# Cross-attention with log-ratio scores, gelu MLP and 8-bit feed-forward layer

A Trainium2 kernel in raw Bass, and a series of changes to it. Each change is traced through the code, then its result is given.

The rows are cut into NC chunks of G = 4 tiles, so a chunk is C = 512 columns, and most working buffers hold two chunks, chosen by `k.buf`. Each of the four compute engines runs its own program of `phase1`, `phase2` and `phase3` through `run_steps`, where `at(lag)` names the chunk a given number of steps behind, so the stages of several chunks overlap. `phase1` normalises x, forms tanh features and value projections; `phase2` forms attention scores, exponentials and the weighted sum; `phase3` runs the MLP, further normalisations and the 8-bit layer. Counting semaphores order the engines, one increment per chunk for most of them. Storage is shared: `diff_c` is `q_c`, the weights `W1_raw` and `W1u` sit in `LN_c`, and the PSUM banks change role from phase to phase.

## The inputs

The reference program's inputs, by name, type and shape:

~~~text
x: float32 [128, 64, 128]
ctx_1024: float32 [128, 64, 128]
L0_xattn_W_diff: float32 [128, 128]
L0_xattn_b_diff: float32 [128]
L0_xattn_ln_g: float32 [128]
L0_xattn_ln_b: float32 [128]
L0_xattn_W1: float32 [512, 128]
L0_xattn_b1: float32 [512]
L0_xattn_W2: float32 [128, 512]
L0_xattn_b2: float32 [128]
L0_ffn_weight: float32 [128, 128]
L0_ffn_bias: float32 [128]
~~~

## The kernel

This version passes the check below.

~~~python
from contextlib import ExitStack
import concourse.bass as bass
from concourse import mybir
F32 = mybir.dt.float32
F32R = mybir.dt.float32r
BF16 = mybir.dt.bfloat16
F16 = mybir.dt.float16
F8 = mybir.dt.float8e4
ALU = mybir.AluOpType
ACT = mybir.ActivationFunctionType
AX = mybir.AxisListType
P = 128
LN_EPS = 1e-5
PROB_EPS = 1e-8
TANH_GAIN, TANH_SHIFT = 0.499, 0.5
E4M3FN_MAX = 448.0
E4M3_SAFE = 128.0
class Chunk:
    def __init__(self, half, odd, lag, chunks):
        self.n = 2 * half + (odd - lag)
        self.pair = half + (odd - lag) // 2
        self.buf = (odd - lag) % 2
        self.live = not isinstance(half, int) or 0 <= self.n < chunks
def wait(eng, sem, count):
    if isinstance(count, int) and count <= 0:
        return
    eng.wait_ge(sem, count)
def is_chunk(k, n):
    return isinstance(k.n, int) and k.n == n
def run_steps(eng, chunks, last_lag, step):
    first = (last_lag + 3) // 2
    for n in range(2 * first):
        step(lambda lag, n=n: Chunk(n // 2, n % 2, lag, chunks))
    with eng.Fori(first, chunks // 2) as half:
        for odd in range(2):
            step(lambda lag, odd=odd: Chunk(half, odd, lag, chunks))
    for n in range(chunks, chunks + last_lag):
        step(lambda lag, n=n: Chunk(n // 2, n % 2, lag, chunks))
def xattn_ffn_kernel(nc, x, ctx_in, W_diff, b_diff, ln_g, ln_b, W1, b1, W2, b2, Wf, bf, out):
    B, S, D = x.shape
    HID = W1.shape[0]
    HB = HID // P
    assert D == P and 2 * S == P
    T = B * S // P
    G = 4
    C = G * D
    NC = T // G
    EPW = 256
    x_d = x.rearrange("b s d -> (b s) d").rearrange("(c t p) d -> c p t d", t=G, p=P)
    ctx_d = ctx_in.rearrange("b s d -> (b s) d").rearrange("(c t p) d -> c p t d", t=G, p=P)
    out_d = out.rearrange("b s d -> (b s) d").rearrange("(c t p) d -> c p t d", t=G, p=P)
    with ExitStack() as ctx:
        def sb(name, shape, dt=F32):
            return ctx.enter_context(nc.sbuf_tensor(name, shape, dt))
        def sem(name):
            return ctx.enter_context(nc.semaphore(name))
        bank = [ctx.enter_context(nc.psum_tensor(f"bank{i}", [P, 512], F32)) for i in range(8)]
        X = sb("X", [P, T * D])
        TQK = sb("TQK", [P, 2 * T * D])
        TQ = TQK[:, 0:T * D]
        TK = TQK[:, T * D:2 * T * D]
        F = sb("F", [P, T * D])
        PV = sb("PV", [P, T * (D + 1)])
        SUM = sb("SUM", [P, 2 * T])
        SUMQ, SUMK = SUM[:, 0:T], SUM[:, T:2 * T]
        NORM = sb("NORM", [P, 2 * T])
        RNORM = sb("RNORM", [P, 2 * T])
        GAINQ = sb("GAINQ", [P, T])
        GAINK = sb("GAINK", [P, T])
        HALFK = sb("HALFK", [P, T])
        SHIFT = sb("SHIFT", [P, T])
        NRATIO = sb("NRATIO", [P, T])
        LRATIO = sb("LRATIO", [P, T])
        VARF = sb("VARF", [P, T])
        RSTDF = sb("RSTDF", [P, T])
        ident = sb("ident", [P, P])
        half_c = sb("half_c", [P, 1])
        pow_c = sb("pow_c", [P, G])
        eps_c = sb("eps_c", [P, G])
        WdT = sb("WdT", [P, D])
        W1h = sb("W1h", [P, HID], F32R)
        W1l = sb("W1l", [P, HID], F32R)
        b1c = sb("b1c", [P, HB])
        b1_raw = sb("b1_raw", [P, HB])
        W2T = sb("W2T", [P, HB * D])
        Wf_raw = sb("Wf_raw", [P, D])
        Wf8 = sb("Wf8", [P, D], F8)
        WfT = sb("WfT", [P, D], BF16)
        ident8 = sb("ident8", [P, P], F8)
        rows = sb("rows", [P, 5 * D])
        bd_r, b2_r, g_r, b_r, bf_r = (rows[:, i * D:(i + 1) * D] for i in range(5))
        row_mean = sb("row_mean", [P, 1])
        g_col = sb("g_col", [P, 1])
        b_col = sb("b_col", [P, 1])
        LN_c = sb("LN_c", [P, 4 * C])
        ctx_c = LN_c[:, 0:2 * C]
        q_c = sb("q_c", [P, 2 * C])
        vT_c = sb("vT_c", [P, 2 * C])
        diff_c, dT_c = q_c, vT_c
        lT_c = sb("lT_c", [P, 2 * C])
        E_c = sb("E_c", [P, 2 * C])
        hTh = sb("hTh", [P, 2 * C], F32R)
        hTl = sb("hTl", [P, 2 * C], F32R)
        xstat = sb("xstat", [P, 2 * G * 6])
        xmv = sb("xmv", [P, 2 * G * 2])
        xgap = sb("xgap", [P, 2 * G])
        xvar = sb("xvar", [P, 2 * G])
        xrstd = sb("xrstd", [P, 2 * G])
        nrden = sb("nrden", [P, 2 * G])
        sso = sb("sso", [P, 2 * G])
        ovar = sb("ovar", [P, 2 * G])
        orstd = sb("orstd", [P, 2 * G])
        hid_c = TQ[:, 0:2 * HB * C]
        h_c = q_c
        x1_c = vT_c
        xq_c = ctx_c[:, 0:C // 2].bitcast(F8)
        xqT_c = ctx_c[:, C:2 * C].bitcast(BF16)
        r16_c = LN_c[:, 2 * C:3 * C].bitcast(F16)
        Wd_raw = E_c[:, 0:D]
        W1_raw, W1u = LN_c[:, 2 * C:2 * C + HB * D], LN_c[:, 3 * C:3 * C + HID]
        W2_raw, W1g = lT_c[:, 0:HID], lT_c[:, C:C + HID]
        wq = [SUM[:, :], NORM[:, :], RNORM[:, :]]
        centre = E_c[:, D:2 * D]
        VT_B, P_B = (bank[0], bank[7]), (bank[1], bank[2])
        D_B, L_B, S_B, EP_B = bank[2], bank[3], (bank[4], bank[7]), ((bank[5], bank[6]), (bank[0], bank[1]))
        M1_B, M2_B, HT_B, XQ_B, FF_B = (bank[0], bank[1]), (bank[2], bank[3]), bank[4], bank[5], bank[6]
        def chunk(t, k, width=C):
            return t[:, bass.ds(k.n * width, width)] if not isinstance(k.n, int) else t[:, k.n * width:(k.n + 1) * width]
        def buf(t, k, width=C):
            return t[:, k.buf * width:(k.buf + 1) * width]
        def tile(t, k, i):
            return t[:, k.buf * C + i * D:k.buf * C + (i + 1) * D]
        def tanh_both(k):
            sides = TQK[:, :].rearrange("p (s c) -> p s c", s=2)
            at = k.n * C
            return sides[:, :, bass.ds(at, C)] if not isinstance(at, int) else sides[:, :, at:at + C]
        def ln_tile(side, k, i):
            at = (2 * k.buf + side) * C + i * D
            return LN_c[:, at:at + D]
        def tiles(ap):
            return ap.rearrange("p (t d) -> p t d", d=D)
        def per_tile(t, k, i=0, n=G):
            at = k.n * G + i
            return t[:, bass.ds(at, n)] if not isinstance(at, int) else t[:, at:at + n]
        def all_tile(t, k, i, width=D, stride=D):
            at = (k.n * G + i) * stride
            return t[:, bass.ds(at, width)] if not isinstance(at, int) else t[:, at:at + width]
        def over_tiles(row):
            return row.unsqueeze(1).broadcast_to([P, G, D])
        def over_features(col):
            return col.unsqueeze(2).broadcast_to([P, G, D])
        def pv_chunk(k):
            w = D + 1
            at = k.n * G * w
            ap = PV[:, bass.ds(at, G * w)] if not isinstance(at, int) else PV[:, at:at + G * w]
            return ap.rearrange("p (t w) -> p t w", w=w)[:, :, 0:D]
        wd_in, bd_in, bd_ready, rows_in, w_in, wf_in, consts = sem("wd_in"), sem("bd_in"), sem("bd_ready"), sem("rows_in"), sem("w_in"), sem("wf_in"), sem("consts")
        rows_ready, wd_ps, wd_sb, w_ps, w_sb = (
            sem("rows_ready"), sem("wd_ps"), sem("wd_sb"), sem("w_ps"), sem("w_sb"))
        b1_ps, w_done, wf_step, wf_q, wf_ps, wf_sb, fb_ready, e_zero = (
            sem("b1_ps"), sem("w_done"), sem("wf_step"), sem("wf_q"), sem("wf_ps"), sem("wf_sb"),
            sem("fb_ready"), sem("e_zero"))
        x_in = [sem(f"x_in{i}") for i in range(2)]
        ctx_sem = [sem(f"ctx_in{i}") for i in range(2)]
        x_bn, x_halves, x_terms = sem("x_bn"), sem("x_halves"), sem("x_terms")
        x_var, x_rstd, xb_ready = sem("x_var"), sem("x_rstd"), sem("xb_ready")
        q_ready, qb_ready, pq_ready = sem("q_ready"), sem("qb_ready"), sem("pq_ready")
        tanh_k, tanh_q = sem("tanh_k"), sem("tanh_q")
        vT_ps, vT_sb, P_ps, P_sb = sem("vT_ps"), sem("vT_sb"), sem("P_ps"), sem("P_sb")
        k_norms, lratio = sem("k_norms"), sem("lratio")
        kscaled = sem("kscaled")
        kpart, ln_ready, diff_ready, lr_ready = sem("kpart"), sem("ln_ready"), sem("diff_ready"), sem("lr_ready")
        dT_ps, dT_sb, lT_ps, lT_sb = sem("dT_ps"), sem("dT_sb"), sem("lT_ps"), sem("lT_sb")
        s_ps, e_ready, ep_ps, rden, f_ready = sem("s_ps"), sem("e_ready"), sem("ep_ps"), sem("rden"), sem("f_ready")
        fvar_ready = sem("fvar_ready")
        h_ready, hT_ps, hi_ready, lo_ready = sem("h_ready"), sem("hT_ps"), sem("hi_ready"), sem("lo_ready")
        m1_ps, gelu_ready, m2_ps, o_ready = sem("m1_ps"), sem("gelu_ready"), sem("m2_ps"), sem("o_ready")
        fln_ready, frstd, ovar_ready, oeps_ready, orstd_ready = (
            sem("fln_ready"), sem("frstd"), sem("ovar_ready"), sem("oeps_ready"), sem("orstd_ready"))
        xn_ready, x1_ready, x1_bn, x1_halves, x1_terms, x1_var, x1_rstd = (
            sem("xn_ready"), sem("x1_ready"), sem("x1_bn"), sem("x1_halves"), sem("x1_terms"), sem("x1_var"),
            sem("x1_rstd"))
        x1b_ready, xq_ready, xqT_ps, xqT_sb, ff_ps, r16_ready, y_ready = (
            sem("x1b_ready"), sem("xq_ready"), sem("xqT_ps"), sem("xqT_sb"), sem("ff_ps"), sem("r16_ready"),
            sem("y_ready"))
        stored = sem("stored")
        row_step = sem("row_step")
        q_norms, shift_ready, nratio_ready, b1_ready = (
            sem("q_norms"), sem("shift_ready"), sem("nratio_ready"), sem("b1_ready"))
        CONSTS = 8
        K_NORM_STEPS = 3
        EARLY = NC - 2
        block = ctx.enter_context(nc.Block())
        @block.sync
        def _(sp):
            def load(k):
                wait(sp, x_var, k.n - 1)
                sp.dma_start(tiles(chunk(X, k)), x_d[k.n]).then_inc(x_in[k.buf], 16)
                wait(sp, tanh_k, k.n - 1)
                wait(sp, vT_ps, k.n - 1)
                sp.dma_start(tiles(buf(ctx_c, k)), ctx_d[k.n]).then_inc(ctx_sem[k.buf], 16)
            for n in range(2):
                load(Chunk(0, n, 0, NC))
            sp.dma_start(W1_raw.rearrange("p (j d) -> p j d", d=D),
                         W1.rearrange("(j p) d -> p j d", p=P)).then_inc(w_in, 16)
            sp.dma_start(W2_raw, W2).then_inc(w_in, 16)
            sp.dma_start(g_col[:, :], ln_g.unsqueeze(1), allow_slow_non_contiguous=True).then_inc(w_in, 16)
            sp.dma_start(b_col[:, :], ln_b.unsqueeze(1), allow_slow_non_contiguous=True).then_inc(w_in, 16)
            sp.dma_start(b1_raw[:, :], b1.rearrange("(j p) -> p j", p=P),
                         allow_slow_non_contiguous=True).then_inc(w_in, 16)
            for n in range(2, 4):
                load(Chunk(n // 2, n % 2, 0, NC))
            for row, vec in ((b2_r, b2), (g_r, ln_g), (b_r, ln_b), (bf_r, bf)):
                sp.dma_start(row, vec.unsqueeze(0).broadcast_to([P, D])).then_inc(rows_in, 16)
            sp.dma_start(Wf_raw[:, :], Wf).then_inc(wf_in, 16)
            with sp.Fori(2, NC // 2) as half:
                for odd in range(2):
                    load(Chunk(half, odd, 0, NC))
            def store(k):
                wait(sp, y_ready, k.n + 1)
                sp.dma_start(out_d[k.n], tiles(chunk(F, k))).then_inc(stored, 16)
            with sp.Fori(0, NC // 2) as half:
                for odd in range(2):
                    store(Chunk(half, odd, 0, NC))
            sp.wait_ge(stored, 16 * NC)
        @block.gpsimd
        def _(pool):
            pool.memset(ident[:, :], 0.0).then_inc(consts, 1)
            pool.wait_ge(consts, 1)
            pool.affine_select(out=ident[:, :], in_=ident[:, :], compare_op=ALU.not_equal, fill=1.0,
                               base=0, pattern=[[-1, P]], channel_multiplier=1).then_inc(consts, 1)
            pool.memset(pow_c[:, :], -0.5).then_inc(consts, 1)
            pool.wait_ge(consts, 3)
            pool.tensor_scalar(centre, ident[:, :], -1.0 / D, None, ALU.add).then_inc(consts, 1)
            pool.memset(eps_c[:, :], LN_EPS).then_inc(consts, 1)
            pool.tensor_copy(ident8[:, :], ident[:, :], saturate=False).then_inc(consts, 1)
            pool.memset(half_c[:, :], TANH_SHIFT).then_inc(consts, 1)
            pool.memset(PV[:, :].rearrange("p (t w) -> p t w", w=D + 1)[:, :, D:D + 1], -1.0).then_inc(consts, 1)
            def phase1(at):
                k = at(0)
                if k.live:
                    pool.wait_ge(x_var, k.n + 1)
                    wait(pool, q_ready, k.n - 1)
                    pool.tensor_tensor(buf(xrstd, k, G), buf(xvar, k, G), pow_c[:, :], ALU.pow).then_inc(x_rstd, 1)
                k = at(1)
                if k.live:
                    pool.wait_ge(q_ready, k.n + 1)
                    pool.tensor_tensor(tiles(chunk(F, k)), tiles(buf(q_c, k)), over_tiles(bd_r),
                                       ALU.add).then_inc(qb_ready, 1)
                if is_chunk(k, 2):
                    pool.wait_ge(w_ps, 1)
                    pool.memset(E_c[:, :], 0.0).then_inc(e_zero, 1)
                    pool.wait_ge(w_sb, 1)
                    pool.tensor_tensor(W1l[:, :], W1g, W1h[:, :].bitcast(F32), ALU.subtract).then_inc(w_done, 1)
            pool.wait_ge(bd_ready, 1)
            run_steps(pool, NC, 1, phase1)
            def phase2(at):
                k = at(0)
                if k.live:
                    wait(pool, dT_ps, k.n - 1)
                    if is_chunk(k, 1):
                        pool.wait_ge(tanh_q, NC)
                    pool.tensor_tensor(tiles(buf(diff_c, k)), tiles(chunk(TK, k)),
                                       over_features(per_tile(GAINK, k)), ALU.mult).then_inc(kscaled, 1)
                    pool.wait_ge(kscaled, k.n + 1)
                    if is_chunk(k, 0):
                        pool.wait_ge(shift_ready, 1)
                    pool.tensor_tensor(tiles(buf(diff_c, k)), tiles(buf(diff_c, k)),
                                       over_features(per_tile(SHIFT, k)), ALU.add).then_inc(kpart, 1)
                    pool.tensor_tensor(tiles(chunk(X, k)), tiles(chunk(X, k)), over_tiles(b_r),
                                       ALU.add).then_inc(xb_ready, 1)
            pool.wait_ge(k_norms, K_NORM_STEPS)
            pool.wait_ge(tanh_q, NC - 1)
            run_steps(pool, NC, 0, phase2)
            n = [0]
            def link(ins):
                n[0] += 1
                ins.then_inc(wf_step, 1)
                pool.wait_ge(wf_step, n[0])
            pool.wait_ge(wf_in, 16)
            link(pool.tensor_scalar(wq[0], Wf_raw[:, :], E4M3FN_MAX, -E4M3FN_MAX, ALU.min, ALU.max))
            link(pool.tensor_scalar(wq[1], wq[0], E4M3_SAFE, -E4M3_SAFE, ALU.min, ALU.max))
            link(pool.tensor_copy(Wf8[:, :], wq[1], saturate=False))
            link(pool.tensor_copy(wq[1], Wf8[:, :]))
            link(pool.tensor_scalar(wq[2], wq[0], 0.5, None, ALU.mult))
            link(pool.tensor_copy(Wf8[:, :], wq[2], saturate=False))
            link(pool.tensor_copy(wq[2], Wf8[:, :]))
            link(pool.tensor_scalar(wq[2], wq[2], 2.0, None, ALU.mult))
            link(pool.tensor_tensor(wq[0], wq[0], wq[0], ALU.mult))
            link(pool.tensor_scalar(wq[0], wq[0], E4M3_SAFE * E4M3_SAFE, None, ALU.is_gt))
            link(pool.tensor_tensor(wq[2], wq[2], wq[1], ALU.subtract))
            link(pool.tensor_tensor(wq[2], wq[2], wq[0], ALU.mult))
            pool.tensor_tensor(wq[1], wq[1], wq[2], ALU.add).then_inc(wf_q, 1)
            def phase3(at):
                k = at(2)
                if k.live:
                    pool.wait_ge(ovar_ready, k.n + 1)
                    wait(pool, xn_ready, k.n - 1)
                    pool.tensor_tensor(buf(ovar, k, G), buf(sso, k, G), eps_c[:, :], ALU.add).then_inc(oeps_ready, 1)
                    pool.wait_ge(oeps_ready, k.n + 1)
                    pool.tensor_tensor(buf(orstd, k, G), buf(ovar, k, G), pow_c[:, :], ALU.pow).then_inc(orstd_ready, 1)
                k = at(6)
                if k.live:
                    pool.wait_ge(r16_ready, k.n + 1)
                    pool.wait_ge(x1b_ready, k.n + 1)
                    pool.tensor_tensor(chunk(F, k), buf(r16_c, k), chunk(F, k), ALU.add).then_inc(y_ready, 1)
                k = at(4)
                if k.live:
                    pool.wait_ge(x1_ready, k.n + 1)
                    pool.tensor_tensor(tiles(chunk(F, k)), tiles(buf(x1_c, k)), over_tiles(bf_r),
                                       ALU.add).then_inc(x1b_ready, 1)
                k = at(0)
                if k.live:
                    pool.wait_ge(h_ready, k.n + 1)
                    pool.tensor_tensor(tiles(chunk(F, k)), tiles(chunk(F, k)), over_tiles(b2_r),
                                       ALU.add).then_inc(fb_ready, 1)
                k = at(3)
                if k.live:
                    pool.wait_ge(x1_var, k.n + 1)
                    wait(pool, xq_ready, k.n - 1)
                    pool.tensor_tensor(buf(xrstd, k, G), buf(xvar, k, G), pow_c[:, :], ALU.pow).then_inc(x1_rstd, 1)
            pool.wait_ge(rows_ready, 1)
            run_steps(pool, NC, 6, phase3)
        @block.scalar
        def _(act):
            act.dma_start(Wd_raw, W_diff).then_inc(wd_in, 16)
            act.dma_start(bd_r, b_diff.unsqueeze(0).broadcast_to([P, D])).then_inc(bd_in, 16)
            act.wait_ge(wd_ps, 1)
            act.activation(WdT[:, :], bank[6][:, 0:D], ACT.Copy).then_inc(wd_sb, 1)
            def phase1(at):
                k = at(0)
                if k.live:
                    act.wait_ge(ctx_sem[k.buf], 16 * (k.pair + 1))
                    for i in range(G):
                        last = act.activation(all_tile(TK, k, i), tile(ctx_c, k, i), ACT.Tanh,
                                              accum_out=per_tile(SUMK, k, i, 1))
                    last.then_inc(tanh_k, 1)
                    act.wait_ge(vT_ps, k.n + 1)
                    wait(act, P_ps, k.n - 1)
                    act.activation(buf(vT_c, k), VT_B[k.buf][:, :], ACT.Copy).then_inc(vT_sb, 1)
                k = at(1)
                if k.live:
                    act.wait_ge(P_ps, k.n + 1)
                    if is_chunk(k, 0):
                        act.wait_ge(consts, CONSTS)
                    act.activation(pv_chunk(k), tiles(P_B[k.buf][:, :]), ACT.Copy).then_inc(P_sb, 1)
                k = at(2)
                if k.live:
                    act.wait_ge(q_ready, k.n + 1)
                    for i in range(G):
                        last = act.activation(all_tile(TQ, k, i), tile(q_c, k, i), ACT.Tanh,
                                              accum_out=per_tile(SUMQ, k, i, 1))
                    last.then_inc(tanh_q, 1)
                if is_chunk(k, 0):
                    act.wait_ge(w_ps, 1)
                    act.wait_ge(w_in, 16 * 5)
                    act.activation(W1u, bank[3][:, :], ACT.Copy)
                    act.activation(W1g, bank[3][:, :], ACT.Identity, scale=g_col[:, 0:1])
                    act.activation(W1h[:, :], bank[3][:, :], ACT.Identity, scale=g_col[:, 0:1])
                    act.activation(W2T[:, :], bank[4][:, :], ACT.Copy).then_inc(w_sb, 1)
            run_steps(act, NC, 2, phase1)
            act.preload_act_table_set("natural_log_exp_and_others")
            def f_rstd(start, end):
                cols = slice(start * G, end * G)
                act.wait_ge(fvar_ready, end)
                act.activation(VARF[:, cols], VARF[:, cols], ACT.Ln, bias=eps_c[:, 0:1]).then_inc(fln_ready, 1)
                act.wait_ge(fln_ready, 1 if start == 0 else 2)
                act.activation(RSTDF[:, cols], VARF[:, cols], ACT.Exp, scale=-0.5).then_inc(frstd, 1)
            def phase2(at):
                k = at(0)
                if k.live:
                    wait(act, lr_ready, k.n - 1)
                    wait(act, lT_ps, k.n - 1)
                    act.activation(LN_c[:, k.buf * 2 * C:(k.buf + 1) * 2 * C].rearrange("p (s c) -> p s c", s=2),
                                   tanh_both(k), ACT.Ln, bias=half_c[:, 0:1], scale=TANH_GAIN).then_inc(ln_ready, 1)
                if is_chunk(k, 0):
                    act.wait_ge(nratio_ready, 1)
                    act.activation(LRATIO[:, :], NRATIO[:, :], ACT.Ln).then_inc(lratio, 1)
                k = at(2)
                if k.live:
                    act.wait_ge(s_ps, k.n + 1)
                    wait(act, ep_ps, k.n - 1)
                    for h in range(2):
                        rows_h = slice(h * S, (h + 1) * S)
                        last = act.activation(tiles(buf(E_c, k))[rows_h, :, rows_h],
                                              tiles(S_B[k.buf][:, :])[rows_h, :, rows_h],
                                              ACT.Exp, scale=-float(D) ** -0.5)
                    last.then_inc(e_ready, 1)
                k = at(1)
                if k.live:
                    wait(act, s_ps, k.n - 1)
                    act.wait_ge(dT_ps, k.n + 1)
                    act.activation(buf(dT_c, k), D_B[:, :], ACT.Copy).then_inc(dT_sb, 1)
                    act.wait_ge(lT_ps, k.n + 1)
                    act.activation(buf(lT_c, k), L_B[:, :], ACT.Copy).then_inc(lT_sb, 1)
                k = at(3)
                if k.live:
                    act.wait_ge(f_ready, k.n + 1)
                    for i in range(G):
                        last = act.activation(all_tile(TK, k, i), all_tile(F, k, i), ACT.Square,
                                              scale=float(D) ** -0.5, accum_out=per_tile(VARF, k, i, 1))
                    last.then_inc(fvar_ready, 1)
                if is_chunk(k, EARLY - 1):
                    f_rstd(0, EARLY)
            act.wait_ge(w_done, 1)
            act.wait_ge(b1_ready, 1)
            act.wait_ge(e_zero, 1)
            run_steps(act, NC, 3, phase2)
            f_rstd(EARLY, NC)
            act.preload_act_table_set("gelu_and_others")
            act.wait_ge(wf_ps, 1)
            act.activation(WfT[:, :], bank[7][:, 0:D], ACT.Copy).then_inc(wf_sb, 1)
            def phase3(at):
                h, m, o, q = at(0), at(1), at(2), at(5)
                def gelu(j):
                    if m.live:
                        act.wait_ge(m1_ps, HB * m.n + (j + 1))
                        if j == 0:
                            wait(act, m2_ps, m.n - 1)
                        act.activation(buf(hid_c, m, HB * C)[:, j * C:(j + 1) * C], M1_B[j % 2][:, :], ACT.Gelu,
                                       bias=b1c[:, j:j + 1]).then_inc(gelu_ready, 1)
                gelu(0)
                gelu(1)
                if h.live:
                    act.wait_ge(hT_ps, h.n + 1)
                    wait(act, m1_ps, HB * (h.n - 1))
                    act.activation(buf(hTh, h), HT_B[:, :], ACT.Copy).then_inc(hi_ready, 1)
                if o.live:
                    act.wait_ge(o_ready, o.n + 1)
                    wait(act, oeps_ready, o.n - 1)
                    for i in range(G):
                        last = act.activation(all_tile(TK, o, i), all_tile(F, o, i), ACT.Square,
                                              scale=float(D) ** -0.5,
                                              accum_out=sso[:, o.buf * G + i:o.buf * G + i + 1])
                    last.then_inc(ovar_ready, 1)
                gelu(2)
                gelu(3)
                if q.live:
                    act.wait_ge(xqT_ps, q.n + 1)
                    wait(act, ff_ps, q.n - 1)
                    act.activation(buf(xqT_c, q), XQ_B[:, :], ACT.Copy).then_inc(xqT_sb, 1)
                    act.wait_ge(ff_ps, q.n + 1)
                    wait(act, y_ready, q.n - 1)
                    act.activation(buf(r16_c, q), FF_B[:, :], ACT.Copy).then_inc(r16_ready, 1)
            run_steps(act, NC, 5, phase3)
        @block.vector
        def _(dve):
            def centre_row(row, steps_before):
                n = steps_before
                dve.tensor_reduce(row_mean[:, :], row, AX.X, ALU.add).then_inc(row_step, 1)
                dve.wait_ge(row_step, n + 1)
                dve.tensor_scalar(row_mean[:, :], row_mean[:, :], 1.0 / D, None, ALU.mult).then_inc(row_step, 1)
                dve.wait_ge(row_step, n + 2)
                return dve.tensor_scalar(row, row, row_mean[:, :], None, ALU.subtract)
            dve.wait_ge(bd_in, 16)
            centre_row(bd_r, 0).then_inc(bd_ready, 1)
            def stats_terms(k, taken, halves):
                st = xstat[:, k.buf * G * 6:(k.buf + 1) * G * 6].rearrange("p (t s) -> p t s", s=6)
                mv = xmv[:, k.buf * G * 2:(k.buf + 1) * G * 2].rearrange("p (t s) -> p t s", s=2)
                gap = buf(xgap, k, G)
                dve.wait_ge(taken, k.n + 1)
                dve.tensor_tensor(mv, st[:, :, 1:3], st[:, :, 4:6], ALU.add)
                dve.tensor_tensor(gap, st[:, :, 1], st[:, :, 4], ALU.subtract).then_inc(halves, 1)
            def stats_halves(k, halves, terms):
                mv = xmv[:, k.buf * G * 2:(k.buf + 1) * G * 2].rearrange("p (t s) -> p t s", s=2)
                gap = buf(xgap, k, G)
                dve.wait_ge(halves, k.n + 1)
                dve.scalar_tensor_tensor(out=gap, in0=gap, scalar=0.25, in1=gap, op0=ALU.mult, op1=ALU.mult)
                dve.tensor_scalar(mv[:, :, 1], mv[:, :, 1], 1.0 / D, LN_EPS, ALU.mult, ALU.add)
                dve.tensor_scalar(mv[:, :, 0], mv[:, :, 0], 0.5, None, ALU.mult).then_inc(terms, 1)
            def stats_var(k, terms, done):
                mv = xmv[:, k.buf * G * 2:(k.buf + 1) * G * 2].rearrange("p (t s) -> p t s", s=2)
                dve.wait_ge(terms, k.n + 1)
                dve.tensor_tensor(buf(xvar, k, G), buf(xgap, k, G), mv[:, :, 1], ALU.add).then_inc(done, 1)
            def k_side_norms():
                dve.wait_ge(tanh_k, NC)
                dve.tensor_scalar(NORM[:, T:2 * T], SUMK, TANH_GAIN, TANH_SHIFT * D + PROB_EPS,
                                  ALU.mult, ALU.add).then_inc(k_norms, 1)
                dve.wait_ge(k_norms, 1)
                dve.reciprocal(RNORM[:, T:2 * T], NORM[:, T:2 * T]).then_inc(k_norms, 1)
                dve.wait_ge(k_norms, 2)
                dve.tensor_scalar(GAINK[:, :], RNORM[:, T:2 * T], -TANH_GAIN, None, ALU.mult)
                dve.tensor_scalar(HALFK[:, :], RNORM[:, T:2 * T], TANH_SHIFT, None, ALU.mult).then_inc(k_norms, 1)
            def phase1(at):
                s, q, r = at(0), at(1), at(3)
                if s.live:
                    dve.wait_ge(x_in[s.buf], 16 * (s.pair + 1))
                    for i in range(G):
                        last = dve.bn_stats(xstat[:, (s.buf * G + i) * 6:(s.buf * G + i + 1) * 6], all_tile(X, s, i))
                    last.then_inc(x_bn, 1)
                if r.live:
                    dve.wait_ge(qb_ready, r.n + 1)
                    dve.wait_ge(P_sb, r.n + 1)
                    dve.tensor_tensor(tiles(chunk(F, r)), tiles(chunk(F, r)), pv_chunk(r), ALU.add).then_inc(pq_ready, 1)
                if is_chunk(r, 0):
                    dve.wait_ge(b1_ps, 1)
                    dve.tensor_tensor(b1c[:, :], bank[5][:, 0:HB], b1_raw[:, :], ALU.add).then_inc(b1_ready, 1)
                if is_chunk(r, NC - 2):
                    k_side_norms()
                if s.live:
                    wait(dve, q_ready, s.n - 1)
                    stats_terms(s, x_bn, x_halves)
                    stats_halves(s, x_halves, x_terms)
                    stats_var(s, x_terms, x_var)
                if q.live:
                    dve.wait_ge(x_rstd, q.n + 1)
                    wait(dve, tanh_q, q.n - 1)
                    wait(dve, qb_ready, q.n - 1)
                    for i in range(G):
                        m = (q.buf * G + i) * 2
                        last = dve.tensor_scalar(tile(q_c, q, i), all_tile(X, q, i), xmv[:, m:m + 1],
                                                 xrstd[:, q.buf * G + i:q.buf * G + i + 1], ALU.subtract, ALU.mult)
                    last.then_inc(q_ready, 1)
            run_steps(dve, NC, 3, phase1)
            dve.wait_ge(tanh_q, NC)
            dve.tensor_scalar(NORM[:, 0:T], SUMQ, TANH_GAIN, TANH_SHIFT * D + PROB_EPS,
                              ALU.mult, ALU.add).then_inc(q_norms, 1)
            dve.wait_ge(q_norms, 1)
            dve.reciprocal(RNORM[:, 0:T], NORM[:, 0:T]).then_inc(q_norms, 1)
            dve.wait_ge(q_norms, 2)
            dve.wait_ge(k_norms, K_NORM_STEPS)
            dve.scalar_tensor_tensor(out=SHIFT[:, :], in0=RNORM[:, 0:T], scalar=TANH_SHIFT, in1=HALFK[:, :],
                                     op0=ALU.mult, op1=ALU.subtract).then_inc(shift_ready, 1)
            dve.tensor_tensor(NRATIO[:, :], NORM[:, T:2 * T], RNORM[:, 0:T], ALU.mult).then_inc(nratio_ready, 1)
            dve.tensor_scalar(GAINQ[:, :], RNORM[:, 0:T], TANH_GAIN, None, ALU.mult).then_inc(q_norms, 1)
            dve.wait_ge(q_norms, 3)
            def phase2(at):
                k = at(0)
                if k.live:
                    dve.wait_ge(kpart, k.n + 1)
                    for i in range(G):
                        last = dve.scalar_tensor_tensor(out=tile(diff_c, k, i), in0=all_tile(TQ, k, i),
                                                        scalar=per_tile(GAINQ, k, i, 1),
                                                        in1=tile(diff_c, k, i), op0=ALU.mult, op1=ALU.add)
                    last.then_inc(diff_ready, 1)
                    dve.wait_ge(ln_ready, k.n + 1)
                    for i in range(G):
                        last = dve.scalar_tensor_tensor(out=ln_tile(1, k, i), in0=ln_tile(0, k, i),
                                                        scalar=per_tile(LRATIO, k, i, 1), in1=ln_tile(1, k, i),
                                                        op0=ALU.add, op1=ALU.subtract)
                    last.then_inc(lr_ready, 1)
                k = at(2)
                if k.live:
                    dve.wait_ge(ep_ps, k.n + 1)
                    for hb in range(2):
                        o = k.buf * G + 2 * hb
                        last = dve.reciprocal(nrden[:, o:o + 2],
                                              EP_B[k.buf][hb][:, :].rearrange("p (t w) -> p t w", w=EPW)[:, :, D])
                    last.then_inc(rden, 1)
                    dve.wait_ge(rden, k.n + 1)
                    for i in range(G):
                        ep = EP_B[k.buf][i // 2][:, (i % 2) * EPW:(i % 2) * EPW + D]
                        last = dve.scalar_tensor_tensor(out=all_tile(F, k, i), in0=ep,
                                                        scalar=nrden[:, k.buf * G + i:k.buf * G + i + 1],
                                                        in1=all_tile(F, k, i), op0=ALU.mult, op1=ALU.add)
                    last.then_inc(f_ready, 1)
            dve.wait_ge(lratio, 1)
            dve.wait_ge(pq_ready, NC)
            run_steps(dve, NC, 2, phase2)
            dve.wait_ge(rows_in, 16 * 4)
            centre_row(b2_r, 2).then_inc(rows_ready, 1)
            def phase3(at):
                h, o, x1, q = at(0), at(2), at(3), at(4)
                if h.live:
                    wait(dve, hT_ps, h.n - 1)
                    if is_chunk(h, EARLY):
                        dve.wait_ge(frstd, 2)
                    dve.tensor_tensor(tiles(buf(h_c, h)), tiles(chunk(F, h)), over_features(per_tile(RSTDF, h)),
                                      ALU.mult).then_inc(h_ready, 1)
                if o.live:
                    dve.wait_ge(m2_ps, o.n + 1)
                    dve.wait_ge(fb_ready, o.n + 1)
                    dve.tensor_tensor(chunk(F, o), M2_B[o.buf][:, :], chunk(F, o), ALU.add).then_inc(o_ready, 1)
                if x1.live:
                    dve.wait_ge(orstd_ready, x1.n + 1)
                    for i in range(G):
                        last = dve.scalar_tensor_tensor(out=all_tile(F, x1, i), in0=all_tile(F, x1, i),
                                                        scalar=orstd[:, x1.buf * G + i:x1.buf * G + i + 1],
                                                        in1=g_r, op0=ALU.mult, op1=ALU.mult)
                    last.then_inc(xn_ready, 1)
                    dve.wait_ge(xn_ready, x1.n + 1)
                    wait(dve, x1b_ready, x1.n - 1)
                    wait(dve, xq_ready, x1.n - 1)
                    dve.tensor_tensor(buf(x1_c, x1), chunk(X, x1), chunk(F, x1), ALU.add).then_inc(x1_ready, 1)
                if q.live:
                    wait(dve, xqT_ps, q.n - 1)
                    dve.wait_ge(x1_rstd, q.n + 1)
                if x1.live:
                    dve.wait_ge(x1_ready, x1.n + 1)
                    for i in range(G):
                        at_i = x1.buf * G + i
                        last = dve.bn_stats(xstat[:, at_i * 6:at_i * 6 + 6], tile(x1_c, x1, i))
                    last.then_inc(x1_bn, 1)
                if q.live:
                    for i in range(G):
                        m = (q.buf * G + i) * 2
                        last = dve.tensor_scalar(tile(xq_c, q, i), tile(x1_c, q, i), xmv[:, m:m + 1],
                                                 xrstd[:, q.buf * G + i:q.buf * G + i + 1],
                                                 ALU.subtract, ALU.mult, saturate=False)
                    last.then_inc(xq_ready, 1)
                if x1.live:
                    wait(dve, x1_rstd, x1.n - 1)
                    stats_terms(x1, x1_bn, x1_halves)
                if h.live:
                    dve.wait_ge(hi_ready, h.n + 1)
                    dve.tensor_tensor(buf(hTl, h), HT_B[:, :], buf(hTh, h).bitcast(F32),
                                      ALU.subtract).then_inc(lo_ready, 1)
                if x1.live:
                    stats_halves(x1, x1_halves, x1_terms)
                    stats_var(x1, x1_terms, x1_var)
            dve.wait_ge(xb_ready, NC)
            dve.wait_ge(frstd, 1)
            run_steps(dve, NC, 4, phase3)
        @block.tensor
        def _(pe):
            pe.wait_ge(consts, CONSTS)
            pe.wait_ge(wd_in, 16)
            pe.matmul(bank[6][:, 0:D], Wd_raw, centre, start=True, stop=True).then_inc(wd_ps, 1)
            def phase1(at):
                k = at(1)
                if is_chunk(k, 1):
                    pe.wait_ge(w_in, 16 * 5)
                    for j in range(HB):
                        pe.transpose(bank[3][:, j * D:(j + 1) * D], W1_raw[:, j * D:(j + 1) * D], ident[:, :])
                        last = pe.matmul(bank[4][:, j * D:(j + 1) * D], W2_raw[:, j * D:(j + 1) * D], centre,
                                         start=True, stop=True)
                    last.then_inc(w_ps, 1)
                if is_chunk(k, 2):
                    pe.wait_ge(w_sb, 1)
                    for j in range(HB):
                        last = pe.matmul(bank[5][:, j:j + 1], W1u[:, j * D:(j + 1) * D], b_col[:, :],
                                         start=True, stop=True)
                    last.then_inc(b1_ps, 1)
                if k.live:
                    if is_chunk(k, 0):
                        pe.wait_ge(wd_sb, 1)
                    pe.wait_ge(vT_sb, k.n + 1)
                    wait(pe, P_sb, k.n - 1)
                    for i in range(G):
                        last = pe.matmul(P_B[k.buf][:, i * D:(i + 1) * D], tile(vT_c, k, i), WdT[:, :],
                                         start=True, stop=True)
                    last.then_inc(P_ps, 1)
                k = at(0)
                if k.live:
                    pe.wait_ge(ctx_sem[k.buf], 16 * (k.pair + 1))
                    wait(pe, vT_sb, k.n - 1)
                    for i in range(G):
                        last = pe.transpose(VT_B[k.buf][:, i * D:(i + 1) * D], tile(ctx_c, k, i), ident[:, :])
                    last.then_inc(vT_ps, 1)
            run_steps(pe, NC, 1, phase1)
            def phase2(at):
                k = at(2)
                if k.live:
                    pe.wait_ge(e_ready, k.n + 1)
                    wait(pe, f_ready, k.n - 1)
                    for i in range(G):
                        o = (i % 2) * EPW
                        last = pe.matmul(EP_B[k.buf][i // 2][:, o:o + D + 1], tile(E_c, k, i),
                                         all_tile(PV, k, i, D + 1, D + 1), start=True, stop=True)
                    last.then_inc(ep_ps, 1)
                k = at(1)
                if k.live:
                    pe.wait_ge(dT_sb, k.n + 1)
                    pe.wait_ge(lT_sb, k.n + 1)
                    wait(pe, e_ready, k.n - 1)
                    for i in range(G):
                        last = pe.matmul(S_B[k.buf][:, i * D:(i + 1) * D], tile(lT_c, k, i), tile(dT_c, k, i),
                                         start=True, stop=True)
                    last.then_inc(s_ps, 1)
                k = at(0)
                if k.live:
                    pe.wait_ge(diff_ready, k.n + 1)
                    wait(pe, dT_sb, k.n)
                    for i in range(G):
                        last = pe.transpose(D_B[:, i * D:(i + 1) * D], tile(diff_c, k, i), ident[:, :])
                    last.then_inc(dT_ps, 1)
                    pe.wait_ge(lr_ready, k.n + 1)
                    wait(pe, lT_sb, k.n)
                    for i in range(G):
                        last = pe.transpose(L_B[:, i * D:(i + 1) * D], ln_tile(1, k, i), ident[:, :])
                    last.then_inc(lT_ps, 1)
            pe.wait_ge(P_sb, NC)
            pe.wait_ge(w_done, 1)
            run_steps(pe, NC, 2, phase2)
            pe.wait_ge(wf_q, 1)
            pe.wait_ge(e_ready, NC)
            pe.transpose(bank[7][:, 0:D], wq[1], ident[:, :]).then_inc(wf_ps, 1)
            def phase3(at):
                h, m, q = at(0), at(1), at(5)
                def mlp1(j):
                    if m.live:
                        if j == 0:
                            pe.wait_ge(hi_ready, m.n + 1)
                            pe.wait_ge(lo_ready, m.n + 1)
                        wait(pe, gelu_ready, HB * m.n + (j - 1))
                        ps = M1_B[j % 2][:, :]
                        w_hi, w_lo = W1h[:, j * P:(j + 1) * P], W1l[:, j * P:(j + 1) * P]
                        pe.matmul(ps, w_hi, buf(hTh, m), start=True, stop=False)
                        pe.matmul(ps, w_hi, buf(hTl, m), start=False, stop=False)
                        pe.matmul(ps, w_lo, buf(hTh, m), start=False, stop=True).then_inc(m1_ps, 1)
                def mlp2(j):
                    if m.live:
                        if j == 0:
                            wait(pe, o_ready, m.n - 1)
                        pe.wait_ge(gelu_ready, HB * m.n + (j + 1))
                        for i in range(G):
                            last = pe.matmul(M2_B[m.buf][:, i * D:(i + 1) * D],
                                             buf(hid_c, m, HB * C)[:, j * C + i * D:j * C + (i + 1) * D],
                                             W2T[:, j * D:(j + 1) * D], start=(j == 0 and i == 0), stop=(j == HB - 1),
                                             skip_group_check=True)
                        if j == HB - 1:
                            last.then_inc(m2_ps, 1)
                mlp1(0)
                mlp1(1)
                if q.live:
                    pe.wait_ge(xq_ready, q.n + 1)
                    wait(pe, xqT_sb, q.n)
                if h.live:
                    pe.wait_ge(h_ready, h.n + 1)
                    wait(pe, lo_ready, h.n)
                    wait(pe, hi_ready, h.n)
                    for i in range(G):
                        last = pe.transpose(HT_B[:, i * D:(i + 1) * D], tile(h_c, h, i), ident[:, :])
                    last.then_inc(hT_ps, 1)
                if q.live:
                    for i in range(G):
                        last = pe.matmul(XQ_B[:, i * D:(i + 1) * D], tile(xq_c, q, i), ident8[:, :],
                                         start=True, stop=True)
                    last.then_inc(xqT_ps, 1)
                mlp2(0)
                mlp1(2)
                mlp2(1)
                mlp1(3)
                mlp2(2)
                mlp2(3)
                if q.live:
                    if is_chunk(q, 0):
                        pe.wait_ge(wf_sb, 1)
                    pe.wait_ge(xqT_sb, q.n + 1)
                    wait(pe, r16_ready, q.n)
                    for i in range(G):
                        last = pe.matmul(FF_B[:, i * D:(i + 1) * D], tile(xqT_c, q, i), WfT[:, :],
                                         start=True, stop=True)
                    last.then_inc(ff_ps, 1)
            pe.wait_ge(f_ready, NC)
            pe.wait_ge(consts, CONSTS)
            run_steps(pe, NC, 5, phase3)
_INS = ['x', 'ctx_1024', 'L0_xattn_W_diff', 'L0_xattn_b_diff', 'L0_xattn_ln_g', 'L0_xattn_ln_b', 'L0_xattn_W1',
        'L0_xattn_b1', 'L0_xattn_W2', 'L0_xattn_b2', 'L0_ffn_weight', 'L0_ffn_bias']
def kernel(**inputs):
    import numpy as _np
    import concourse.bacc as _bacc
    from concourse import mybir as _mybir
    from concourse.bass_utils import run_bass_kernel_spmd as _run
    nc = _bacc.Bacc("TRN2", target_bir_lowering=False, num_devices=1)
    arrays, args = {}, []
    for name in _INS:
        a = _np.ascontiguousarray(inputs[name])
        arrays[f"in_{name}_dram"] = a
        args.append(nc.dram_tensor(f"in_{name}_dram", a.shape, _mybir.dt.from_np(a.dtype), kind="ExternalInput").ap())
    shape = arrays["in_x_dram"].shape
    args.append(nc.dram_tensor("out_0_dram", shape, _mybir.dt.float32, kind="ExternalOutput").ap())
    xattn_ffn_kernel(nc, *args)
    r = _run(nc, [arrays], core_ids=[0])
    return r.results[0]["out_0_dram"]
~~~

## The check

Each version is built for the chip and then run in the instruction-level simulator with its race detector on. The run must end, and the outputs must be finite and agree with the reference within bounds. A version can fail by a data race (a PSUM bank conflict among them), a semaphore race, a deadlock, NaN or inf, wrong values, a read of memory that it has not written, or a refusal by the build. The simulator fills memory that was never written with NaN and refuses most reads of bytes that still belong to an earlier tile.

## Change 1, to the kernel above

~~~diff
--- before.py
+++ after.py
@@ -250,8 +250,6 @@
                 if is_chunk(k, 2):
                     pool.wait_ge(w_ps, 1)
                     pool.memset(E_c[:, :], 0.0).then_inc(e_zero, 1)
-                    pool.wait_ge(w_sb, 1)
-                    pool.tensor_tensor(W1l[:, :], W1g, W1h[:, :].bitcast(F32), ALU.subtract).then_inc(w_done, 1)
             pool.wait_ge(bd_ready, 1)
             run_steps(pool, NC, 1, phase1)
             def phase2(at):
@@ -270,6 +268,7 @@
                     pool.tensor_tensor(tiles(chunk(X, k)), tiles(chunk(X, k)), over_tiles(b_r),
                                        ALU.add).then_inc(xb_ready, 1)
             pool.wait_ge(k_norms, K_NORM_STEPS)
+            pool.wait_ge(qb_ready, NC)
             pool.wait_ge(tanh_q, NC - 1)
             run_steps(pool, NC, 0, phase2)
             n = [0]
@@ -355,7 +354,6 @@
                     act.wait_ge(w_ps, 1)
                     act.wait_ge(w_in, 16 * 5)
                     act.activation(W1u, bank[3][:, :], ACT.Copy)
-                    act.activation(W1g, bank[3][:, :], ACT.Identity, scale=g_col[:, 0:1])
                     act.activation(W1h[:, :], bank[3][:, :], ACT.Identity, scale=g_col[:, 0:1])
                     act.activation(W2T[:, :], bank[4][:, :], ACT.Copy).then_inc(w_sb, 1)
             run_steps(act, NC, 2, phase1)
@@ -492,11 +490,12 @@
                     dve.wait_ge(qb_ready, r.n + 1)
                     dve.wait_ge(P_sb, r.n + 1)
                     dve.tensor_tensor(tiles(chunk(F, r)), tiles(chunk(F, r)), pv_chunk(r), ALU.add).then_inc(pq_ready, 1)
-                if is_chunk(r, 0):
-                    dve.wait_ge(b1_ps, 1)
-                    dve.tensor_tensor(b1c[:, :], bank[5][:, 0:HB], b1_raw[:, :], ALU.add).then_inc(b1_ready, 1)
-                if is_chunk(r, NC - 2):
+                if is_chunk(r, NC - 3):
                     k_side_norms()
+                    dve.wait_ge(w_sb, 1)
+                    dve.scalar_tensor_tensor(out=W1l[:, :], in0=bank[3][:, :], scalar=g_col[:, 0:1],
+                                             in1=W1h[:, :].bitcast(F32), op0=ALU.mult,
+                                             op1=ALU.subtract).then_inc(w_done, 1)
                 if s.live:
                     wait(dve, q_ready, s.n - 1)
                     stats_terms(s, x_bn, x_halves)
@@ -524,6 +523,8 @@
             dve.tensor_tensor(NRATIO[:, :], NORM[:, T:2 * T], RNORM[:, 0:T], ALU.mult).then_inc(nratio_ready, 1)
             dve.tensor_scalar(GAINQ[:, :], RNORM[:, 0:T], TANH_GAIN, None, ALU.mult).then_inc(q_norms, 1)
             dve.wait_ge(q_norms, 3)
+            dve.wait_ge(b1_ps, 1)
+            dve.tensor_tensor(b1c[:, :], bank[5][:, 0:HB], b1_raw[:, :], ALU.add).then_inc(b1_ready, 1)
             def phase2(at):
                 k = at(0)
                 if k.live:
@@ -625,12 +626,6 @@
                         last = pe.matmul(bank[4][:, j * D:(j + 1) * D], W2_raw[:, j * D:(j + 1) * D], centre,
                                          start=True, stop=True)
                     last.then_inc(w_ps, 1)
-                if is_chunk(k, 2):
-                    pe.wait_ge(w_sb, 1)
-                    for j in range(HB):
-                        last = pe.matmul(bank[5][:, j:j + 1], W1u[:, j * D:(j + 1) * D], b_col[:, :],
-                                         start=True, stop=True)
-                    last.then_inc(b1_ps, 1)
                 if k.live:
                     if is_chunk(k, 0):
                         pe.wait_ge(wd_sb, 1)
@@ -648,6 +643,10 @@
                         last = pe.transpose(VT_B[k.buf][:, i * D:(i + 1) * D], tile(ctx_c, k, i), ident[:, :])
                     last.then_inc(vT_ps, 1)
             run_steps(pe, NC, 1, phase1)
+            pe.wait_ge(w_sb, 1)
+            for j in range(HB):
+                last = pe.matmul(bank[5][:, j:j + 1], W1u[:, j * D:(j + 1) * D], b_col[:, :], start=True, stop=True)
+            last.then_inc(b1_ps, 1)
             def phase2(at):
                 k = at(2)
                 if k.live:
~~~

The change computes `W1l` on the vector engine from `bank[3]`, moves `k_side_norms` one step earlier, moves the `b1` matmuls and the `b1c` add after `phase1`, and adds a `qb_ready` wait. Two things are to be checked: whether `bank[3]`, `bank[5]` and `W1u` keep their contents until their last readers finish, and whether the vector waits on `tanh_k` and `w_sb` can be met there.

The scalar reads of `bank[3]` precede `w_sb`. The new vector instruction reads the bank after `dve.wait_ge(w_sb, 1)` and raises `w_done`; the next writers, the `L_B` transposes, stand behind `pe.wait_ge(w_done, 1)`. The moved matmuls read `W1u`, write `bank[5]` and raise `b1_ps` to 1, for which the moved add waits before raising `b1_ready`. `act.wait_ge(b1_ready, 1)` precedes both the `ACT.Ln` of chunk 1 that overwrites `W1u` and every `e_ready`, which the `EP_B` writes of `bank[5]` need. All three keep their contents.

`k_side_norms` now runs in vector step NC. `tanh_k` reaches NC in scalar step NC - 1; what comes before it needs `q_ready` at NC - 3 and, for the last load, `x_var` at NC - 2, both raised in vector step NC - 3. `w_sb` needs `w_ps` from tensor step 2. Both waits can be met.

`k_norms` now proves `qb_ready` only to NC - 2. `pool.wait_ge(qb_ready, NC)` covers the remaining `q_c` reads, and gpsimd's own `phase1` supplies all NC increments.

Verdict: it passes the check.

Result: the version passed the check.

## Change 2, on top of change 1

~~~diff
--- before.py
+++ after.py
@@ -118,7 +118,7 @@
         r16_c = LN_c[:, 2 * C:3 * C].bitcast(F16)
         Wd_raw = E_c[:, 0:D]
         W1_raw, W1u = LN_c[:, 2 * C:2 * C + HB * D], LN_c[:, 3 * C:3 * C + HID]
-        W2_raw, W1g = lT_c[:, 0:HID], lT_c[:, C:C + HID]
+        W2_raw = lT_c[:, 0:HID]
         wq = [SUM[:, :], NORM[:, :], RNORM[:, :]]
         centre = E_c[:, D:2 * D]
         VT_B, P_B = (bank[0], bank[7]), (bank[1], bank[2])
@@ -268,7 +268,6 @@
                     pool.tensor_tensor(tiles(chunk(X, k)), tiles(chunk(X, k)), over_tiles(b_r),
                                        ALU.add).then_inc(xb_ready, 1)
             pool.wait_ge(k_norms, K_NORM_STEPS)
-            pool.wait_ge(qb_ready, NC)
             pool.wait_ge(tanh_q, NC - 1)
             run_steps(pool, NC, 0, phase2)
             n = [0]
~~~

The change deletes the `W1g` view of `lT_c` and removes the gpsimd wait for `qb_ready` to reach `NC` before `phase2`. Two things are to be checked: whether no remaining instruction names `W1g`, and whether the gpsimd read of `q_c` for chunk `NC - 2` is ordered before the first `kscaled` write to `diff_c` by the waits on `k_norms` and `tanh_q`.

In the version it starts from, the scalar activation that wrote `W1g` and the gpsimd subtraction that read it are already gone. The name is a view with no storage of its own, and `W2_raw` keeps its columns, so that place holds.

`diff_c` is `q_c`, and NC is even, so chunks NC - 2 and 0 share buffer 0, columns 0 to 511. The gpsimd add for chunk NC - 2 reads that buffer and is the one that takes `qb_ready` to NC - 1. The `kscaled` multiply of chunk 0 writes it; its `wait(pool, dT_ps, k.n - 1)` returns at once. `k_norms` is raised at r = NC - 3, after a wait for `qb_ready` at NC - 2. `tanh_q` at NC - 1 follows `q_ready` at NC - 1, before which the vector engine waited only for `qb_ready` at NC - 3.

So NC - 2 adds are proven complete and the next one is not: a data race on `q_c`. A chip would not be harmed, since each core finishes its share of its own 16 partitions first (the Trainium skill, "GPSIMD Engine Reference").

Verdict: it fails with a data race.

Result: the version failed with a data race.

~~~text
RaceCondition: Single-core race (core 0)
WRITE(q_c) without proper synchronization with prior op READ(q_c) which is Pool instruction #45, but this WRITE is only synchronized with Pool instructions through #44.
Prior Instruction I-218 :  PL TensorTensor out=[dt.float32@F_set:R[Pool_tmp_223][[8192, 128], [1, 512]]] in=[dt.float32@q_c_set:[[1024, 128], [1, 512]], dt.float32@rows_set:[[640, 128], [0, 4], [1, 128]]] op=AluOpType.add  update:S[qb_ready]++1
Current Instruction I-231 :  PL TensorTensor wait:S[tanh_q]>=15 out=[dt.float32@q_c_set:[[1024, 128], [1, 512]]] in=[dt.float32@TQK_set+8192:[[16384, 128], [1, 512]], dt.float32@GAINK_set:[[64, 128], [1, 4], [0, 128]]] op=AluOpType.mult  update:S[kscaled]++1
~~~

## Change 3, on top of change 1

~~~diff
--- before.py
+++ after.py
@@ -118,7 +118,7 @@
         r16_c = LN_c[:, 2 * C:3 * C].bitcast(F16)
         Wd_raw = E_c[:, 0:D]
         W1_raw, W1u = LN_c[:, 2 * C:2 * C + HB * D], LN_c[:, 3 * C:3 * C + HID]
-        W2_raw, W1g = lT_c[:, 0:HID], lT_c[:, C:C + HID]
+        W2_raw = lT_c[:, 0:HID]
         wq = [SUM[:, :], NORM[:, :], RNORM[:, :]]
         centre = E_c[:, D:2 * D]
         VT_B, P_B = (bank[0], bank[7]), (bank[1], bank[2])
@@ -626,6 +626,12 @@
                         last = pe.matmul(bank[4][:, j * D:(j + 1) * D], W2_raw[:, j * D:(j + 1) * D], centre,
                                          start=True, stop=True)
                     last.then_inc(w_ps, 1)
+                if is_chunk(k, 2):
+                    pe.wait_ge(w_sb, 1)
+                    for j in range(HB):
+                        last = pe.matmul(bank[5][:, j:j + 1], W1u[:, j * D:(j + 1) * D], b_col[:, :],
+                                         start=True, stop=True)
+                    last.then_inc(b1_ps, 1)
                 if k.live:
                     if is_chunk(k, 0):
                         pe.wait_ge(wd_sb, 1)
@@ -643,10 +649,6 @@
                         last = pe.transpose(VT_B[k.buf][:, i * D:(i + 1) * D], tile(ctx_c, k, i), ident[:, :])
                     last.then_inc(vT_ps, 1)
             run_steps(pe, NC, 1, phase1)
-            pe.wait_ge(w_sb, 1)
-            for j in range(HB):
-                last = pe.matmul(bank[5][:, j:j + 1], W1u[:, j * D:(j + 1) * D], b_col[:, :], start=True, stop=True)
-            last.then_inc(b1_ps, 1)
             def phase2(at):
                 k = at(2)
                 if k.live:
~~~

The change deletes the `W1g` view and moves the `W1u` by `b_col` matmuls back into the tensor engine's `phase1` at chunk 2, leaving the `b1c` add after the vector engine's `phase1`. Two things are to be checked: whether `bank[5]` keeps the `b1` columns until that add reads them, and whether the tensor engine's wait on `w_sb` at chunk 2 can be met without a cycle.

In tensor step 3 the matmuls write columns 0 to 3 of `bank[5]` and raise `b1_ps` to 1. The rest of `phase1` writes banks 0, 7, 1 and 2 through `VT_B` and `P_B`, with the weights in banks 3 and 4. The next write of `bank[5]` is the `EP_B` matmul of chunk 0, which waits for `e_ready` at 1. The scalar engine raises that only after `act.wait_ge(b1_ready, 1)`, and `b1_ready` comes from the add itself. The columns stay, and the same `b1_ready` keeps the `ACT.Ln` of chunk 1 off `W1u`.

`w_sb` is raised at the end of scalar step 2. That step needs `vT_ps` at 3, `P_ps` at 2 and `w_ps` at 1, all raised by tensor step 2; `q_ready` at 1 from vector step 1; and `w_in` at 80 from five DMAs queued behind two loads whose waits are skipped. The load of chunk 2, which it also needs, waits for counts of 1 that step 0 of the vector, scalar and tensor engines supplies. Tensor step 2 itself needs `vT_sb` at 2, from scalar step 1. The tensor engine waits for `w_sb` only in step 3, after all its part is issued, so no cycle forms.

The deleted `W1g` view already had neither writer nor reader.

Verdict: it passes the check.

Result: the version passed the check.

## Change 4, to the kernel above

~~~diff
--- before.py
+++ after.py
@@ -524,6 +524,8 @@
             dve.tensor_tensor(NRATIO[:, :], NORM[:, T:2 * T], RNORM[:, 0:T], ALU.mult).then_inc(nratio_ready, 1)
             dve.tensor_scalar(GAINQ[:, :], RNORM[:, 0:T], TANH_GAIN, None, ALU.mult).then_inc(q_norms, 1)
             dve.wait_ge(q_norms, 3)
+            dve.wait_ge(b1_ps, 1)
+            dve.tensor_tensor(b1c[:, :], bank[5][:, 0:HB], b1_raw[:, :], ALU.add).then_inc(b1_ready, 1)
             def phase2(at):
                 k = at(0)
                 if k.live:
~~~

The change adds a second vector add of `bank[5]` and `b1_raw` into `b1c` after the `q_norms` waits, incrementing `b1_ready` again and keeping the first add. Two things are to be checked: whether `bank[5]` still holds the `b1` columns until the second add has read it, and whether the second write of `b1c` is ordered before the `gelu` activations that read it.

The `b1` columns reach `bank[5]` in tensor step 3, with `b1_ps` at 1, which meets both vector waits. The next writer is the `EP_B` matmul of chunk 0, in tensor `phase2` step 2. In step 0 of that phase the tensor engine passes `pe.wait_ge(diff_ready, k.n + 1)`, a wait for 1. The vector engine raises `diff_ready` in its own `phase2`, which stands after the second add, and its queue is strict FIFO. So `bank[5]` is read before it is rewritten, although `b1_ready` at 1 is already given by the first add.

The second add takes `bank[5]` and `b1_raw` as inputs and not `b1c`, so it writes the same values again. The readers are the `ACT.Gelu` activations of scalar `phase3`. Before them, scalar `phase2` runs `act.wait_ge(f_ready, k.n + 1)` for every chunk, up to NC. `f_ready` is raised in vector `phase2`, behind the second add in the same FIFO queue. The rewrite of `b1c` is therefore complete before the first read, and the extra increment of `b1_ready` still satisfies `act.wait_ge(b1_ready, 1)`.

Verdict: it passes the check.

Result: the version passed the check.
